# A change to a kernel

A Trainium2 kernel in Tile. Each change is traced through the code before it is run; then its result is given, and at the end why.

## The inputs

From the reference program:

~~~python
kernel_name = 'mk_hybrid_d2_jaxref_r8_4ea434'
~~~

The reference program's inputs, by name, type and shape:

~~~text
L0_attn_a_x: float32 [2, 1024, 128]
L0_attn_a_qkv_w: float32 [384, 128]
L0_attn_a_qkv_b: float32 [384]
L0_attn_a_out_w: float32 [128, 128]
L0_attn_a_out_b: float32 [128]
L0_attn_b_W_in: float32 [256, 128]
L0_attn_b_b_in: float32 [256]
L0_attn_b_W_s: float32 [128, 128]
L0_attn_b_b_s: float32 [128]
L0_attn_b_W_o: float32 [128, 128]
L0_attn_b_b_o: float32 [128]
L0_ffn_w_gate: int32 [384, 128]
L0_ffn_w_up: int32 [384, 128]
L0_ffn_w_down: int32 [128, 384]
L1_attn_a_W_q: float32 [128, 128]
L1_attn_a_W_k: float32 [128, 128]
L1_attn_a_W_v: float32 [128, 128]
L1_attn_a_W_o: float32 [128, 128]
L1_attn_a_W_down_kv: float32 [128, 32]
L1_attn_a_W_up_k: float32 [32, 128]
L1_attn_a_W_up_v: float32 [32, 128]
L1_attn_b_in_proj_w: float32 [560, 128]
L1_attn_b_conv_w: float32 [128, 1, 4]
L1_attn_b_conv_b: float32 [128]
L1_attn_b_out_proj_w: float32 [128, 144]
L1_attn_b_ln_g: float32 [128]
L1_attn_b_ln_b: float32 [128]
L1_attn_b_gn_g: float32 [128]
L1_attn_b_gn_b: float32 [128]
L1_attn_b_A_log: float32 [128, 16]
L1_attn_b_D: float32 [128]
L1_ffn_w1_w: float32 [512, 128]
L1_ffn_w1_s: float32 [512]
L1_ffn_w2_w: float32 [512, 128]
L1_ffn_w2_s: float32 [512]
L1_ffn_h1_w: float32 [512, 512]
L1_ffn_h1_s: float32 [512]
L1_ffn_h2_w: float32 [512, 512]
L1_ffn_h2_s: float32 [512]
L1_ffn_w3_w: float32 [128, 512]
L1_ffn_w3_s: float32 [128]
~~~

## The kernel

This version passes the check below. Parts that the changes do not touch are left out, as marked.

~~~python
import math
from contextlib import ExitStack
import numpy as np
import concourse.bacc as bacc
import concourse.bass as bass
import concourse.tile as tile
from concourse import bass_utils, mybir
from concourse._compat import with_exitstack
# ... lines 9 to 14 stand in the diff
B = 2
S = 1024
D = 128
P = 128
NT = S // P
H = 16
HD = 8
HALF = S // 2
FF0 = 384
FF1 = 512
DL = 32
DS = 16
KW = 4
EPS = 1e-5
# ... lines 29 to 37 stand in the diff
R_QKVB, R_OUTB, R_BO, R_W3S = 0, 384, 512, 640
N_ROWS = 768
@with_exitstack
def network(ctx: ExitStack, tc: tile.TileContext, i: dict, out: bass.AP):
    nc = tc.nc
    const = ctx.enter_context(tc.tile_pool(name="const", bufs=1))
    work = ctx.enter_context(tc.tile_pool(name="work", bufs=2))
    small = ctx.enter_context(tc.tile_pool(name="small", bufs=2))
    psum = ctx.enter_context(tc.tile_pool(name="psum", bufs=2, space=bass.MemoryType.PSUM))
    serial = [0]
    def name(what):
# ... lines 49 to 58 stand in the diff
    def mid(what):
        return psum.tile([P, 512], F32, tag="mid", name=name(what))
    def acc(what):
        return psum.tile([P, 512], F32, tag="acc", name=name(what))
    def flat(t):
        return t.rearrange("p a b -> p (a b)")
    X = []
    for b in range(B):
        xb = const.tile([P, NT, D], F32, name=f"x_{b}")
        for g in range(2):
# ... lines 69 to 73 left out
    def load(key, shape, engine, dtype=F32):
        t = const.tile(shape, dtype, name=key)
        engine.dma_start(out=t, in_=i[key])
        return t
    w0a = load("w0a", [P, 512], nc.scalar)
    rows = const.tile([P, N_ROWS], F32, name="rows")
    nc.scalar.dma_start(out=rows, in_=i["rows"].partition_broadcast(P))
    cols = load("cols", [P, N_COLS], nc.scalar)
    w0i = work.tile([P, 9 * P], I32, tag="w16", name="w0i", bufs=4)
    nc.gpsimd.dma_start(out=w0i, in_=i["w0ffn"])
    w0b = load("w0b", [P, 512], nc.gpsimd)
    w1a = load("w1a", [P, 544], nc.gpsimd)
# ... lines 86 to 92 stand in the diff
    make_identity(nc, ident)
    eps = const.tile([P, 1], F32, name="eps")
    nc.vector.memset(eps, EPS)
    band = const.tile([P, len(OFFSETS), NQ], F32, name="band")
# ... lines 97 to 106 stand in the diff
        out=m44, in_=m44, pattern=[[-HD, 4], [-32, 4]], compare_op=ALU.is_ge, fill=0.0,
        base=0, channel_multiplier=1,
    )
    nc.gpsimd.affine_select(
        out=m44, in_=m44, pattern=[[HD, 4], [32, 4]], compare_op=ALU.is_ge, fill=0.0,
        base=HD - 1, channel_multiplier=-1,
# ... lines 113 to 122 stand in the diff
        for t in range(NT):
# ... lines 124 to 133 stand in the diff
                y[:, t, :], x[:, t, :], mv[:, t, 0:1], rstd[:, t : t + 1], ALU.subtract, ALU.mult
            )
        return y
    def transposed(x, write):
        for g in range(2):
            ps = mid("tr")
            for t in range(4):
                nc.tensor.transpose(ps[:, t * P : (t + 1) * P], x[:, 4 * g + t, :], ident)
            write(g, ps)
    def features(x, what):
        t = w4([P, S], what)
        def write(g, ps):
            if g:
                nc.vector.tensor_copy(t[:, 512:], ps)
            else:
                nc.scalar.copy(t[:, :512], ps)
        transposed(x, write)
        return t
    def project(w, x, rows_out=P, more=()):
        ps = big("proj")
        pairs = [(w, x), *more]
        for h in range(2):
            for n, (a, c) in enumerate(pairs):
                nc.tensor.matmul(
                    ps[:rows_out, h, :], a, c[:, h * 512 : (h + 1) * 512],
                    start=n == 0, stop=n == len(pairs) - 1,
                )
        return ps
    def to_tokens(pairs, write):
        for g in range(2):
            ps = mid("tok")
            for t in range(4):
                at = slice((4 * g + t) * P, (4 * g + t + 1) * P)
                for n, (a, w) in enumerate(pairs):
                    nc.tensor.matmul(
                        ps[:, t * P : (t + 1) * P], a[:, at], w,
                        start=n == 0, stop=n == len(pairs) - 1,
                    )
            write(g, ps.rearrange("p (t d) -> p t d", d=D))
    def add_to(x):
        def write(g, ps):
            xs = x[:, 4 * g : 4 * g + 4, :]
            nc.vector.tensor_tensor(xs, xs, ps, ALU.add)
        return write
    def masked(side, dst, ps, j):
        if side:
            nc.scalar.activation(dst, ps, AF.Copy, scale=mask4[:, j : j + 1])
        else:
            nc.vector.tensor_scalar(dst, ps, mask4[:, j : j + 1], None, ALU.mult)
    def row(r, n=NT):
        return rows[:, r : r + D].unsqueeze(1).to_broadcast([P, n, D])
    def dilated(b):
        x = X[b]
        xn = layernorm(x, "xn")
        nc.gpsimd.tensor_tensor(x, x, row(R_OUTB), ALU.add)
        xp = w4([P, 2, HALF], "xp")
        def write(g, ps):
            src = ps.rearrange("p (t r) -> p r t", r=2)
            dst = xp[:, :, g * 256 : (g + 1) * 256]
            if g:
                nc.vector.tensor_copy(dst, src)
# ... lines 195 to 202 stand in the diff
                nc.tensor.matmul(
# ... lines 204 to 226 stand in the diff
            for part in range(2):
# ... lines 228 to 234 stand in the diff
                else:
                    for j in range(4):
# ... lines 237 to 300 stand in the diff
        nc.gpsimd.tensor_scalar(
            w0f[:, c * FF0 : (c + 1) * FF0], w0i[:, c * FF0 : (c + 1) * FF0], 1.0 / 127.0, None, ALU.mult
        )
    def ffn0(b):
        x = X[b]
        xT = features(layernorm(x, "xn"), "xT")
        h = w16([P, 3, S], "h")
        for c in range(3):
            pg = project(w0f[:, c * P : (c + 1) * P], xT)
            g = w4([P, S], "g")
# ... lines 311 to 316 left out
    def recurrence(b):
        x = X[b]
        xn = layernorm(x, "xn")
        nc.gpsimd.tensor_tensor(x, x, xn, ALU.add)
        nc.gpsimd.tensor_tensor(x, x, row(R_BO), ALU.add)
        xT = features(xn, "xT")
        pg = project(w0b[:, 0:128], xT)
        g = w4([P, S], "gate")
        nc.scalar.activation(g, flat(pg), AF.Sigmoid, bias=col(C_BIN))
        pv = project(w0b[:, 128:256], xT)
        val = w4([P, S], "val")
        nc.vector.tensor_scalar(val, flat(pv), col(C_BIN + 1), None, ALU.add)
        a = w4([P, S], "a")
        nc.vector.tensor_scalar(a, g, -1.0, 1.0, ALU.mult, ALU.add)
        psv = project(w0b[:, 256:384], val)
        sv = w4([P, S], "sv")
        nc.scalar.activation(sv, flat(psv), AF.Tanh, bias=col(C_BS))
        bb = w4([P, S], "bb")
        nc.vector.tensor_tensor(bb, g, sv, ALU.mult)
# ... lines 336 to 451 stand in the diff
        h0 = w16([P, 4, S], "h0")
        for c in range(4):
            p1 = project(w1f[:, c * P : (c + 1) * P], xT)
            t = w4([P, S], "silu")
            nc.scalar.activation(t, flat(p1), AF.Silu, scale=col(C_S1 + c))
            p2 = project(w1f[:, FF1 + c * P : FF1 + (c + 1) * P], xT)
            nc.vector.scalar_tensor_tensor(
                h0[:, c, :], flat(p2), col(C_S2 + c), t, ALU.mult, ALU.mult
            )
        for base, scale in ((1024, C_H1), (3072, C_H2)):
            h1 = w16([P, 4, S], "h1")
            for c in range(4):
                pairs = [
                    (w1f[:, base + k * FF1 + c * P : base + k * FF1 + (c + 1) * P], h0[:, k, :])
                    for k in range(4)
                ]
# ... lines 468 to 479 stand in the diff
    gmean = const.tile([P, 8, 16], F32, name="gmean")
    nc.vector.memset(gmean, 1.0 / 16.0)
    nc.gpsimd.affine_select(
        out=gmean, in_=gmean, pattern=[[-16, 8], [0, 16]], compare_op=ALU.is_ge, fill=0.0,
        base=0, channel_multiplier=1,
    )
    nc.gpsimd.affine_select(
        out=gmean, in_=gmean, pattern=[[16, 8], [0, 16]], compare_op=ALU.is_ge, fill=0.0,
# ... lines 488 to 499 stand in the diff
        nc.gpsimd.tensor_tensor(x, x, u, ALU.add)
        hn = layernorm(u, "hn")
        hT = w4([P, S], "hT")
        def write(g, ps):
            nc.vector.tensor_scalar(
                hT[:, g * 512 : (g + 1) * 512], ps, col(C_LNG), col(C_LNB), ALU.mult, ALU.add
# ... lines 506 to 512 stand in the diff
        zs = w4([P, S], "zs")
        nc.scalar.activation(zs, flat(pz), AF.Silu)
        xc = w4([P, S], "xc")
        nc.vector.tensor_scalar(xc, xs[:, :S], col(C_CW), None, ALU.mult)
# ... lines 517 to 528 stand in the diff
        e = w4([P, S], "e")
        nc.scalar.activation(e, dt, AF.Abs)
        nc.vector.tensor_scalar(dt, dt, 0.0, None, ALU.max)
        nc.scalar.activation(e, e, AF.Exp, scale=-1.0)
        w = w4([P, S], "w")
        nc.vector.tensor_scalar(w, e, 1.0, None, ALU.add)
        lw = w4([P, S], "lw")
        nc.scalar.activation(lw, w, AF.Ln)
        nc.vector.scalar_tensor_tensor(w, w, 1.0, e, ALU.subtract, ALU.subtract)
        nc.gpsimd.tensor_tensor(dt, dt, lw, ALU.add)
# ... lines 539 to 583 stand in the diff
        gv = sm([P, 1], "gn_v")
# ... lines 585 to 596 stand in the diff
        to_tokens([(y, w1b[:, 560:688]), (ss, w1bs), (hT, w1b[:, 384:512])], add_to(x))
    def store(b):
        for g in range(2):
            nc.sync.dma_start(
# ... lines 601 to 609 stand in the diff
    n, m = w.shape[0] // P, w.shape[1]
# ... lines 611 to 620 stand in the diff
        "w0a": np.concatenate([v[a0 + "qkv_w"].T, v[a0 + "out_w"].T], 1),
        "w0ffn": np.concatenate(
            [v[f0 + "w_gate"].T, v[f0 + "w_up"].T, _stacked(v[f0 + "w_down"].T)], 1
        ),
# ... lines 625 to 632 stand in the diff
        ),
        "cols": np.concatenate(
            [_columns(v[b0 + "b_in"]), _columns(v[b0 + "b_s"]), v[b1 + "conv_w"].reshape(D, KW)]
            + [_columns(v[b1 + k]) for k in ("conv_b", "ln_g", "ln_b", "gn_g", "gn_b", "D")]
            + [v[b1 + "A_log"]]
            + [_columns(v[f1 + k]) for k in ("w1_s", "w2_s", "h1_s", "h2_s")], 1
        ),
        "rows": np.concatenate(
            [v[a0 + "qkv_b"], v[a0 + "out_b"], v[b0 + "b_o"], v[f1 + "w3_s"]]
# ... lines 642 to 654 left out
~~~

## The check

Each version is built for the chip and then run in the instruction-level simulator with its race detector on. The run must end, and the outputs must be finite and agree with the reference within bounds. A version can fail by a data race, a semaphore race, a deadlock, NaN or inf, wrong values, a read of memory that it has not written, or a refusal by the build. The simulator fills memory that was never written with NaN and refuses most reads of bytes that still belong to an earlier tile. Tile gives a tile its slot at its first write; tiles of one tag take their slots in the order in which the code first writes them, while other ready work may be reordered; a deadlock over slots is found when the kernel is built. The race detector takes semaphore waits and drains, with what follows from them, as order. Queue order serves between TensorE's matmuls and transposes, except in the row-tile case below; on another engine it does not order a compute instruction's write after an earlier compute instruction's read, whatever the distance. It also counts as data races, when nothing orders them, two engines on one PSUM bank and 32-partition quadrant, reads included; two matmuls from different row tiles of one tiling mode into one bank and quadrant; and two Pool instructions in which different Q7 cores both read or both write the same 16 partitions, the cores being counted from each operand's start partition. A wait on an engine's compute instruction covers its earlier compute instructions. Most reads of SBUF or PSUM bytes last written under another tensor's name are refused, padding included.

## Change 1, to the kernel above

~~~diff
--- before.py
+++ after.py
@@ -9,6 +9,8 @@
 from concourse.masks import make_identity
 F32 = mybir.dt.float32
 I32 = mybir.dt.int32
+F32R = mybir.dt.float32r
+BF16 = mybir.dt.bfloat16
 AF = mybir.ActivationFunctionType
 ALU = mybir.AluOpType
 AX = mybir.AxisListType
@@ -29,9 +31,11 @@
 QK_EPS = 1e-6
 WIN = 8
 LOWEST = -3.0e38
-BLOCKS = [(q0, min(104, HALF - q0), min(max(q0 - WIN, 0), HALF - P)) for q0 in range(0, HALF, 104)]
+LEAD = 12
+MAGIC = 0x5F3759DF
+NQ, NKEY = 48, 64
+BLOCKS = [(q0, min(NQ, HALF - q0), min(max(q0 - WIN, 0), HALF - NKEY)) for q0 in range(0, HALF, NQ)]
 OFFSETS = sorted({q0 - k0 for q0, _, k0 in BLOCKS})
-NQ = 104
 C_BIN, C_BS, C_CW, C_CB, C_LNG, C_LNB, C_GNG, C_GNB, C_D, C_ALOG, C_S1, C_S2, C_H1, C_H2 = (
     0, 2, 3, 7, 8, 9, 10, 11, 12, 13, 29, 33, 37, 41)
 N_COLS = 45
@@ -49,10 +53,10 @@
         serial[0] += 1
         return f"{what}_{serial[0]}"
     def w4(shape, what):
-        return work.tile(shape, F32, tag="w4", name=name(what), bufs=16)
+        return work.tile(shape, F32, tag="w4", name=name(what), bufs=12)
     def w16(shape, what):
         return work.tile(shape, F32, tag="w16", name=name(what), bufs=4)
-    def sm(shape, what, bufs=2):
+    def sm(shape, what, bufs=1):
         return small.tile(shape, F32, tag=what, name=name(what), bufs=bufs)
     def big(what):
         return psum.tile([P, 2, 512], F32, tag="big", name=name(what))
@@ -86,7 +90,8 @@
     w1up = load("w1up", [DL, 256], nc.gpsimd)
     w1f = load("w1ffn", [P, 5632], nc.sync)
     w1b = load("w1b", [P, 688], nc.gpsimd)
-    w1bs = load("w1bs", [DS, D], nc.gpsimd)
+    w1bs = load("w1bs", [P, D], nc.gpsimd)
+    w1g = load("w1g", [P, 192], nc.gpsimd)
     def col(c, n=1):
         return cols[:, c : c + n]
     ident = const.tile([P, P], F32, name="ident")
@@ -97,10 +102,12 @@
     nc.vector.memset(band, 1.0)
     for m, off in enumerate(OFFSETS):
         for sign in (1, -1):
-            nc.gpsimd.affine_select(
-                out=band[:, m, :], in_=band[:, m, :], pattern=[[-sign, NQ]],
-                compare_op=ALU.is_ge, fill=0.0, base=WIN - sign * off, channel_multiplier=sign,
-            )
+            for r in range(2):
+                at = band[NKEY * r : NKEY * (r + 1), m, :]
+                nc.gpsimd.affine_select(
+                    out=at, in_=at, pattern=[[-sign, NQ]], compare_op=ALU.is_ge, fill=0.0,
+                    base=WIN - sign * off, channel_multiplier=sign,
+                )
     m44 = const.tile([P, 4, 4], F32, name="m44")
     nc.vector.memset(m44, 1.0)
     nc.gpsimd.affine_select(
@@ -113,10 +120,31 @@
     )
     mask4 = const.tile([P, 4], F32, name="mask4")
     nc.vector.tensor_reduce(mask4, m44, AX.X, ALU.add)
-    hones = const.tile([P, 4, 32], F32, name="hones")
-    nc.vector.memset(hones, 0.0)
-    for j in range(4):
-        nc.vector.memset(hones[:, j, j * HD : (j + 1) * HD], 1.0)
+    spare = {}
+    for n in sorted({nq for _, nq, _ in BLOCKS}):
+        spare[n] = const.tile([1, 2, NKEY], F32, name=f"spare_{n}")
+        nc.vector.memset(spare[n], 0.0)
+        nc.vector.memset(spare[n][:, :, n:], 1.0)
+    unit = const.tile([1, H * (HD + 1)], F32, name="unit")
+    nc.vector.memset(unit, 1.0)
+    vds0 = []
+    for k in range(3):
+        vd = const.tile([P, H, HD + 1], F32, name=f"vd0_{k}")
+        nc.vector.memset(vd, 1.0)
+        vds0.append(vd)
+    def rsqrt(var, n):
+        v = sm([P, n], "rs_v", 2)
+        nc.vector.tensor_scalar(v, var, EPS, None, ALU.add)
+        t = sm([P, n], "rs_t", 2)
+        y = sm([P, n], "rs_y", 2)
+        nc.vector.tensor_scalar(t.bitcast(I32), v.bitcast(I32), 1, None, ALU.logical_shift_right)
+        nc.vector.tensor_scalar(y.bitcast(I32), t.bitcast(I32), -1, MAGIC, ALU.mult, ALU.add)
+        nc.vector.tensor_scalar(v, v, -0.5, None, ALU.mult)
+        for _ in range(4):
+            nc.vector.tensor_tensor(t, y, y, ALU.mult)
+            nc.vector.tensor_tensor(t, t, v, ALU.mult)
+            nc.vector.scalar_tensor_tensor(y, t, 1.5, y, ALU.add, ALU.mult)
+        return y
     def layernorm(x, what):
         st = sm([P, NT, 6], "ln_st")
         mv = sm([P, NT, 2], "ln_mv")
@@ -124,10 +152,7 @@
             nc.vector.bn_stats(st[:, t, :], x[:, t, :])
         for t in range(NT):
             nc.vector.bn_aggr(mv[:, t, :], st[:, t, :])
-        std = sm([P, NT], "ln_std")
-        nc.scalar.activation(std, mv[:, :, 1], AF.Sqrt, bias=eps)
-        rstd = sm([P, NT], "ln_rstd")
-        nc.vector.reciprocal(rstd, std)
+        rstd = rsqrt(mv[:, :, 1], NT)
         y = w4([P, NT, D], what)
         for t in range(NT):
             nc.vector.tensor_scalar(
@@ -195,8 +220,8 @@
             else:
                 nc.scalar.copy(dst, src)
         transposed(xn, write)
-        qk = w16([P, 2, 4, 256], "qk")
-        n2 = sm([P, 2, 4, 32], "n2", 1)
+        qk = [w4([P, 4, 256], "qk") for _ in range(2)]
+        n2 = sm([P, 2, 4, 32], "n2")
         for r in range(2):
             for t in range(4):
                 ps = mid("qk")
@@ -204,23 +229,23 @@
                     ps[:, :256], xp[:, r, t * P : (t + 1) * P], w0a[:, :256], start=True, stop=True
                 )
                 nc.vector.tensor_tensor(
-                    qk[:, r, t, :], ps[:, :256], rows[:, R_QKVB : R_QKVB + 256], ALU.add
-                )
-                sq = sm([P, 256], "sq", 2)
-                nc.scalar.activation(sq, qk[:, r, t, :], AF.Square)
-                nc.vector.tensor_reduce(
-                    n2[:, r, t, :], sq.rearrange("p (h e) -> p h e", e=HD), AX.X, ALU.add
-                )
-        norm = sm([P, 2, 4, 32], "norm", 1)
+                    qk[r][:, t, :], ps[:, :256], rows[:, R_QKVB : R_QKVB + 256], ALU.add
+                )
+            sq = w4([P, 4, 256], "sq")
+            nc.scalar.activation(sq, qk[r], AF.Square)
+            nc.vector.tensor_reduce(
+                n2[:, r], sq.rearrange("p t (h e) -> p t h e", e=HD), AX.X, ALU.add
+            )
+        norm = sm([P, 2, 4, 32], "norm")
         nc.scalar.activation(norm, n2, AF.Sqrt)
         nc.vector.tensor_scalar(norm, norm, QK_EPS, None, ALU.add)
-        rnorm = sm([P, 2, 4, 32], "rnorm", 1)
+        rnorm = sm([P, 2, 4, 32], "rnorm")
         nc.vector.reciprocal(rnorm, norm)
         kT = w4([P, 2, HALF], "kT")
         qd = w16([P, 4, 2, HALF], "qd")
         for r in range(2):
             for t in range(4):
-                z = qk[:, r, t, :].rearrange("p (h e) -> p h e", e=HD)
+                z = qk[r][:, t, :].rearrange("p (h e) -> p h e", e=HD)
                 nc.gpsimd.tensor_tensor(
                     z, z, rnorm[:, r, t, :].unsqueeze(2).to_broadcast([P, 32, HD]), ALU.mult
                 )
@@ -228,7 +253,7 @@
                 ps = mid("qkT")
                 for t in range(4):
                     nc.tensor.transpose(
-                        ps[:, t * P : (t + 1) * P], qk[:, r, t, part * P : (part + 1) * P], ident
+                        ps[:, t * P : (t + 1) * P], qk[r][:, t, part * P : (part + 1) * P], ident
                     )
                 if part:
                     nc.scalar.copy(kT[:, r, :], ps)
@@ -237,64 +262,73 @@
                         masked(r, qd[:, j, r, :], ps, j)
         oT = w4([P, S], "oT")
         oTr = oT.rearrange("p (t r) -> p r t", r=2)
-        held = {}
-        def scores(r, q0, nq, k0):
+        def scores(n, q0, nq, k0):
             pv = mid("v")
-            nc.tensor.matmul(
-                pv[:, :D], xp[:, r, k0 : k0 + P], w0a[:, 256:384], start=True, stop=True
-            )
-            vd = w4([P, 4, 4, 32], "vd")
-            nc.gpsimd.memset(vd, 0.0)
-            bias = rows[:, R_QKVB + 256 : R_QKVB + 384].rearrange("p (g j e) -> p g j e", j=4, e=HD)
-            for j in range(4):
-                nc.vector.tensor_tensor(
-                    vd[:, :, j, j * HD : (j + 1) * HD],
-                    pv[:, :D].rearrange("p (g j e) -> p g j e", j=4, e=HD)[:, :, j, :],
-                    bias[:, :, j, :], ALU.add,
-                )
-            pe = w16([P, H, NQ], "pe")
-            for pair in range(2):
-                sc = big("sc")
-                for u in range(2):
-                    g = 2 * pair + u
+            for r in range(2):
+                nc.tensor.matmul(
+                    pv[NKEY * r : NKEY * (r + 1), :D], xp[:, r, k0 : k0 + NKEY], w0a[:, 256:384],
+                    start=True, stop=True,
+                )
+            vd = vds0[n % 3]
+            nc.vector.tensor_tensor(
+                vd[:, :, :HD], pv[:, :D].rearrange("p (h e) -> p h e", e=HD),
+                rows[:, R_QKVB + 256 : R_QKVB + 384].rearrange("p (h e) -> p h e", e=HD), ALU.add,
+            )
+            sc = big("sc")
+            for g in range(4):
+                for r in range(2):
+                    at = sc[NKEY * r : NKEY * (r + 1), g // 2, (g % 2) * 4 * nq : (g % 2 + 1) * 4 * nq]
                     nc.tensor.matmul(
-                        sc[:, u, : 4 * nq].rearrange("p (j q) -> p j q", j=4),
-                        kT[32 * g : 32 * g + 32, r, k0 : k0 + P],
+                        at.rearrange("p (j q) -> p j q", j=4),
+                        kT[32 * g : 32 * g + 32, r, k0 : k0 + NKEY],
                         qd[32 * g : 32 * g + 32, :, r, q0 : q0 + nq],
                         start=True, stop=True,
                     )
-                nc.scalar.activation(
-                    pe[:, 8 * pair : 8 * pair + 8, :nq].rearrange("p (u j) q -> p u j q", u=2),
-                    sc[:, :, : 4 * nq].rearrange("p u (j q) -> p u j q", j=4),
-                    AF.Exp,
-                )
+            pe = w4([P, H, NQ], "pe")
+            nc.scalar.activation(
+                pe[:, :, :nq].rearrange("p (u h) q -> p u h q", u=2),
+                sc[:, :, : 8 * nq].rearrange("p u (h q) -> p u h q", q=nq), AF.Exp,
+            )
             m = OFFSETS.index(q0 - k0)
-            for eng, h0, h1 in ((nc.vector, 0, 5), (nc.gpsimd, 5, 8), (nc.vector, 8, 16)):
+            for eng, h0, h1 in ((nc.vector, 0, 10), (nc.gpsimd, 10, 16)):
                 eng.tensor_tensor(
                     pe[:, h0:h1, :nq], pe[:, h0:h1, :nq],
                     band[:, m, :nq].unsqueeze(1).to_broadcast([P, h1 - h0, nq]), ALU.mult,
                 )
-            held[r, q0] = vd, pe
-        def values(r, q0, nq, k0):
-            vd, pe = held.pop((r, q0))
+            return vd, pe
+        def values(q0, nq, vd, pe):
             po = acc("av")
-            for ones in (False, True):
-                for g in range(4):
-                    for j in range(4):
-                        nc.tensor.matmul(
-                            po[32 * g : 32 * g + 32, 256 * ones : 256 * ones + nq],
-                            hones[:, j, :] if ones else vd[:, g, j, :],
-                            pe[:, 4 * g + j, :nq], start=j == 0, stop=j == 3,
-                        )
-            rden = sm([P, NQ], "rden")
-            nc.vector.reciprocal(rden[:, :nq], po[:, 256 : 256 + nq])
-            nc.vector.tensor_tensor(oTr[:, r, q0 : q0 + nq], po[:, :nq], rden[:, :nq], ALU.mult)
-        steps = [(r, *block) for r in range(2) for block in BLOCKS]
-        for n, at in enumerate(steps):
-            scores(*at)
-            if n:
-                values(*steps[n - 1])
-        values(*steps[-1])
+            w = HD + 1
+            nc.tensor.matmul(
+                po[:, : H * w], spare[nq].rearrange("o r q -> o (r q)"), unit,
+                start=True, stop=False, skip_group_check=True,
+            )
+            for h in range(H):
+                for r in range(2):
+                    nc.tensor.matmul(
+                        po[NKEY * r : NKEY * r + nq, h * w : (h + 1) * w],
+                        pe[NKEY * r : NKEY * (r + 1), h, :nq], vd[NKEY * r : NKEY * (r + 1), h, :],
+                        start=False, stop=True, skip_group_check=True,
+                    )
+            pn = po[:, : H * w].rearrange("p (h e) -> p h e", e=w)
+            rden = sm([P, H], "rden0", 2)
+            nc.vector.reciprocal(rden, pn[:, :, HD])
+            ot = sm([P, H, HD], "ot", 2)
+            nc.vector.tensor_tensor(
+                ot, pn[:, :, :HD], rden.unsqueeze(2).to_broadcast([P, H, HD]), ALU.mult
+            )
+            ps = mid("oT")
+            nc.tensor.transpose(ps[:, :P], ot.rearrange("p h e -> p (h e)"), ident)
+            nc.scalar.copy(
+                oTr[:, :, q0 : q0 + nq], ps[:, :P].rearrange("p (r q) -> p r q", r=2)[:, :, :nq]
+            )
+        held = None
+        for n, (q0, nq, k0) in enumerate(BLOCKS):
+            now = (q0, nq, *scores(n, q0, nq, k0))
+            if held:
+                values(*held)
+            held = now
+        values(*held)
         to_tokens([(oT, w0a[:, 384:512])], add_to(x))
     w0f = const.tile([P, 9 * P], F32, name="w0f")
     for c in range(3):
@@ -336,116 +370,231 @@
         h = w4([P, S], "hs")
         nc.vector.tensor_tensor_scan(h, a, bb, 0.0, ALU.mult, ALU.add)
         to_tokens([(h, w0b[:, 384:512])], add_to(x))
-    NU = 2 * S - P
-    decay = const.tile([P, NU], F32, name="decay")
+    grow = const.tile([P, 2, S], F32, name="grow")
     nc.gpsimd.iota(
-        decay, pattern=[[1, NU]], base=-(S - P), channel_multiplier=-1,
+        grow[:, 0, :], pattern=[[1, S]], base=-HALF, channel_multiplier=0,
         allow_small_or_imprecise_dtypes=True,
     )
-    nc.scalar.activation(decay, decay, AF.Abs)
-    nc.scalar.activation(decay, decay, AF.Exp, scale=-0.01)
-    def full_attention(b):
-        x = X[b]
-        xT = features(layernorm(x, "xn"), "xT")
-        pq = project(w1a[:, 0:128], xT)
-        qT = w4([P, S], "qT")
-        nc.scalar.copy(qT, flat(pq))
-        pkv = project(w1a[:, 128:256], xT, more=[(w1a[:, 256:384], xT)])
-        kv = w4([P, S], "kv")
-        nc.vector.tensor_copy(kv, flat(pkv))
-        pl = project(w1a[:, 512:544], kv, rows_out=DL)
-        lat = w4([DL, S], "lat")
-        nc.scalar.copy(lat, flat(pl[:DL]))
-        pk = project(w1up[:, 0:128], lat)
-        kd = w16([P, 4, S], "kd")
-        for u in range(2):
-            for j in range(4):
-                masked(u, kd[:, j, u * 512 : (u + 1) * 512], pk[:, u, :], j)
-        vd = w16([P, NT, 4, 4, 32], "vd")
-        nc.gpsimd.memset(vd, 0.0)
-        def write(n, ps):
-            src = ps.rearrange("p t (g j e) -> p t g j e", j=4, e=HD)
-            for j in range(4):
-                dst = vd[:, 4 * n : 4 * n + 4, :, j, j * HD : (j + 1) * HD]
-                nc.vector.tensor_copy(dst, src[:, :, :, j, :])
-        to_tokens([(lat, w1up[:, 128:256])], write)
-        den, out_ps, weights, tails = {}, {}, {}, []
-        def scores(qb, h):
-            g, j = h % 4, h // 4
-            if h == 0:
-                den[qb] = sm([P, H], "den")
-            sc = big("sc")
-            for u in range(2):
+    nc.scalar.activation(grow[:, 1, :], grow[:, 0, :], AF.Exp, scale=-0.01)
+    nc.scalar.activation(grow[:, 0, :], grow[:, 0, :], AF.Exp, scale=0.01)
+    NU = 2 * S - P
+    fix = const.tile([P, NU], F32, name="fix")
+    nc.gpsimd.iota(
+        fix, pattern=[[1, NU]], base=-(S - P), channel_multiplier=-1,
+        allow_small_or_imprecise_dtypes=True,
+    )
+    nc.vector.tensor_scalar(fix, fix, 0.0, None, ALU.max)
+    nc.scalar.activation(fix, fix, AF.Exp, scale=-0.02)
+    wkv = const.tile([P, P], F32, name="wkv")
+    nc.gpsimd.tensor_tensor(wkv, w1a[:, 128:256], w1a[:, 256:384], ALU.add)
+    W = HD + 1
+    vds = []
+    for b in range(B):
+        vd = const.tile([P, NT, (H - 1) * W + 32], F32, name=f"vd_{b}")
+        nc.gpsimd.memset(vd, 1.0)
+        vds.append(vd)
+    ones = w4([32, S], "ones")
+    nc.gpsimd.memset(ones, 1.0)
+    dram = ctx.enter_context(tc.tile_pool(name="dram", bufs=1, space=bass.MemoryType.DRAM))
+    NK = 34
+    split = [
+        [dram.tile([H, NK, S], F32, name=f"split_{b}_{k}") for k in range(4)] for b in range(B)
+    ]
+    for b in range(B):
+        for k in (2, 3):
+            nc.sync.dma_start(out=split[b][k][:, 32:34, :], in_=ones)
+    def full_attention():
+        def prepare(b):
+            x = X[b]
+            xT = features(layernorm(x, "xn"), "xT")
+            def parts(ps, side, form, scale):
+                t = w4([P, S], "scaled")
+                nc.vector.scalar_tensor_tensor(
+                    t, flat(ps), scale, grow[:, form ^ side ^ 1, :], ALU.mult, ALU.mult
+                )
+                hi = w4([P, S], "hi")
+                nc.scalar.copy(hi.bitcast(F32R), t)
+                lo = w4([P, S], "lo")
+                nc.gpsimd.tensor_tensor(lo.bitcast(F32R), t, hi, ALU.subtract)
+                dst = split[b][2 * side + form]
+                for k, part in enumerate((hi, lo, hi, lo) if side else (hi, hi, lo, lo)):
+                    nc.sync.dma_start(out=dst[:, 8 * k : 8 * k + 8, :], in_=part)
+            pq = project(w1a[:, 0:128], xT)
+            parts(pq, 0, 0, 1.0 / math.sqrt(D))
+            pkv = project(wkv, xT)
+            kv = w4([P, S], "kv")
+            nc.vector.tensor_copy(kv, flat(pkv))
+            pl = project(w1a[:, 512:544], kv, rows_out=DL)
+            lat = w4([DL, S], "lat")
+            nc.scalar.copy(lat, flat(pl[:DL]))
+            pk = project(w1up[:, 0:128], lat)
+            parts(pk, 1, 0, 1.0)
+            parts(pq, 0, 1, 1.0 / math.sqrt(D))
+            parts(pk, 1, 1, 1.0)
+            def write(n, ps):
+                v = vds[b][:, 4 * n : 4 * n + 4, : H * W].rearrange("p t (h e) -> p t h e", e=W)
+                nc.vector.tensor_copy(v[:, :, :, :HD], ps.rearrange("p t (h e) -> p t h e", e=HD))
+            to_tokens([(lat, w1up[:, 128:256])], write)
+        held = {}
+        def fetch(b, pair):
+            t = w16([P, 2, 2, S], "qk")
+            for form in range(2):
+                for side in range(2):
+                    n = NK if side else 32
+                    for c in range(2):
+                        nc.sync.dma_start(
+                            out=t[64 * c : 64 * c + n, form, side, :],
+                            in_=split[b][2 * side + form][2 * pair + c, :n],
+                        )
+            held[b, pair] = t, sm([P, 2, 2, NT], "m2", 3)
+        def rows_of(t, form, side, c, n, at, cols):
+            return t[64 * c : 64 * c + n, form, side, at : at + cols].bitcast(F32R)
+        def maxima(b, pair, c, t, half):
+            qk, m2 = held[b, pair]
+            ps = mid("sc")
+            nc.tensor.matmul(
+                ps, rows_of(qk, 0, 0, c, 32, t * P, P), rows_of(qk, 0, 1, c, 32, half * 512, 512),
+                start=True, stop=True,
+            )
+            junk = work.tile([P, 512], BF16, tag="junk", name=name("junk"), bufs=2)
+            at = S - P - t * P + half * 512
+            nc.vector.tensor_tensor_reduce(
+                out=junk, in0=ps, in1=fix[:, at : at + 512], scale=1.0, scalar=LOWEST,
+                op0=ALU.mult, op1=ALU.max, accum_out=m2[:, half, c, t : t + 1],
+            )
+        def shift(b, pair):
+            qk, m2 = held[b, pair]
+            m = sm([P, 2 * NT], "m", 2)
+            nc.vector.tensor_tensor(
+                m, m2[:, 0].rearrange("p c t -> p (c t)"), m2[:, 1].rearrange("p c t -> p (c t)"),
+                ALU.max,
+            )
+            ps = mid("mT")
+            nc.tensor.transpose(ps[: 2 * NT, :P], m, ident)
+            hl = sm([2 * NT, 2, P], "mhl", 2)
+            nc.scalar.activation(hl[:, 0, :].bitcast(F32R), ps[: 2 * NT, :P], AF.Copy, scale=-1.0)
+            nc.vector.scalar_tensor_tensor(
+                hl[:, 1, :].bitcast(F32R), ps[: 2 * NT, :P], -1.0, hl[:, 0, :],
+                ALU.mult, ALU.subtract,
+            )
+            for form in (1, 0):
+                for c in range(2):
+                    for part in range(2):
+                        r = 64 * c + 32 + part
+                        nc.sync.dma_start(
+                            out=qk[r : r + 1, form, 0, :].rearrange("o (t n) -> o t n", n=P),
+                            in_=hl[NT * c : NT * c + NT, part, :],
+                        )
+        def weights(b, pair, kb, c, half):
+            qk, _ = held[b, pair]
+            sc = flat(big("sc"))
+            q0 = half * 512
+            d = min(max(kb * P - q0, 0), 512)
+            cuts = [(1, 0, d, 0), (0, d, 512 - d, d)]
+            diagonal = q0 <= kb * P < q0 + 512
+            if diagonal:
+                cuts.append((1, d, P, 512))
+            for form, at, n, to in cuts:
+                if n:
+                    nc.tensor.matmul(
+                        sc[:, to : to + n], rows_of(qk, form, 1, c, NK, kb * P, P),
+                        rows_of(qk, form, 0, c, NK, q0 + at, n), start=True, stop=True,
+                    )
+            n = 512 + P * diagonal
+            pe = w4([P, S], "pe")
+            nc.scalar.activation(pe[:, :n], sc[:, :n], AF.Exp)
+            if diagonal:
+                here, there = pe[:, d : d + P], pe[:, 512 : 512 + P]
+                nc.gpsimd.affine_select(
+                    out=here, in_=here, pattern=[[1, P]], compare_op=ALU.is_ge, fill=0.0,
+                    base=0, channel_multiplier=-1,
+                )
+                nc.gpsimd.affine_select(
+                    out=there, in_=there, pattern=[[-1, P]], compare_op=ALU.is_ge, fill=0.0,
+                    base=-1, channel_multiplier=1,
+                )
+                nc.gpsimd.tensor_tensor(here, here, there, ALU.add)
+            return pe
+        sums, outs = {}, {}
+        def values(b, pair, kb, pes):
+            if kb == 0:
+                sums[b, pair] = acc("o")
+            po = sums[b, pair]
+            for k, pe in enumerate(pes):
+                at = (2 * pair + k // 2) * W
                 nc.tensor.matmul(
-                    sc[:, u, :],
-                    qT[32 * g : 32 * g + 32, qb * P : (qb + 1) * P],
-                    kd[32 * g : 32 * g + 32, j, u * 512 : (u + 1) * 512],
-                    start=True, stop=True,
-                )
-            y = w4([P, S], "y")
-            top = sm([P, 1], "top", 4)
-            u0 = S - P - qb * P
-            nc.vector.tensor_tensor_reduce(
-                out=y, in0=flat(sc), in1=decay[:, u0 : u0 + S], scale=1.0 / math.sqrt(D),
-                scalar=LOWEST, op0=ALU.mult, op1=ALU.max, accum_out=top,
-            )
-            ntop = sm([P, 1], "ntop", 4)
-            nc.gpsimd.tensor_scalar(ntop, top, -1.0, None, ALU.mult)
-            pe = w4([P, S], "pe")
-            nc.scalar.activation(pe, y, AF.Exp, bias=ntop, accum_out=den[qb][:, 4 * g + j : 4 * g + j + 1])
-            weights[qb, h] = pe
-        def values(qb, h):
-            g, j = h % 4, h // 4
-            pe = weights.pop((qb, h))
-            if h == 0:
-                out_ps[qb] = acc("o")
-            pt = w4([P, NT, P], "pt")
-            for u in range(2):
-                ps = mid("pT")
-                for t in range(4):
-                    at = (4 * u + t) * P
-                    nc.tensor.transpose(ps[:, t * P : (t + 1) * P], pe[:, at : at + P], ident)
-                dst = flat(pt[:, 4 * u : 4 * u + 4, :])
-                if u:
-                    nc.scalar.copy(dst, ps)
-                else:
-                    nc.vector.tensor_copy(dst, ps)
-            for t in range(NT):
-                nc.tensor.matmul(
-                    out_ps[qb][32 * g : 32 * g + 32, :P], vd[:, t, g, j, :], pt[:, t, :],
-                    start=j == 0 and t == 0, stop=j == 3 and t == NT - 1,
-                )
-            if h == H - 1:
-                finish(qb)
-        def finish(qb):
-            po = out_ps.pop(qb)
-            rden = sm([P, H], "rden")
-            nc.vector.reciprocal(rden, den.pop(qb))
-            spread = sm([P, H, HD], "spread")
-            nc.vector.tensor_copy(spread, rden.unsqueeze(2).to_broadcast([P, H, HD]))
-            rb = sm([P, P], "rb")
-            oT = sm([P, P], "oTs")
-            def sums():
-                nc.tensor.transpose(po[:, P : 2 * P], spread.rearrange("p h e -> p (h e)"), ident)
-                nc.scalar.copy(rb, po[:, P : 2 * P])
-            def divide():
-                nc.vector.tensor_tensor(oT, rb, po[:, :P], ALU.mult)
-            def outwards():
-                nc.tensor.matmul(po[:, 2 * P : 3 * P], oT, w1a[:, 384:512], start=True, stop=True)
-                nc.vector.tensor_tensor(x[:, qb, :], x[:, qb, :], po[:, 2 * P : 3 * P], ALU.add)
-            tails.extend([sums, divide, outwards])
-        steps = [(qb, h) for qb in range(NT) for h in range(H)]
-        late = 2
-        for n, at in enumerate(steps):
-            scores(*at)
-            if tails:
-                tails.pop(0)()
-            if n >= late:
-                values(*steps[n - late])
-        for at in steps[-late:]:
-            values(*at)
-        for step in tails:
-            step()
+                    po[32 * k : 32 * k + 32, :], vds[b][:, kb, at : at + 32], pe[:, :512],
+                    start=kb == 0, stop=kb == NT - 1,
+                )
+            if kb == NT - 1:
+                finish(b, pair)
+        def finish(b, pair):
+            po = sums.pop((b, pair))
+            if pair == 0:
+                outs[b] = w4([P, NT, D], "att")
+            o = outs[b]
+            ev = w4([P, 512], "ev")
+            nc.scalar.copy(ev, po)
+            ps = mid("oT")
+            for t in range(4):
+                nc.tensor.transpose(ps[:, t * P : (t + 1) * P], ev[:, t * P : (t + 1) * P], ident)
+            pt = ps.rearrange("p (t k e) -> p t k e", t=4, k=4)
+            rden = sm([P, 4, 4], "rden", 2)
+            nc.vector.reciprocal(rden, pt[:, :, :, HD])
+            for half in range(2):
+                dst = o[:, 4 * half : 4 * half + 4, 16 * pair : 16 * pair + 16]
+                nc.vector.tensor_tensor(
+                    dst.rearrange("p t (c e) -> p t c e", e=HD), pt[:, :, half::2, :HD],
+                    rden[:, :, half::2].unsqueeze(3).to_broadcast([P, 4, 2, HD]), ALU.mult,
+                )
+            if pair == 7:
+                for half in range(2):
+                    ps = mid("oTT")
+                    for t in range(4):
+                        nc.tensor.transpose(
+                            ps[:, t * P : (t + 1) * P], o[:, 4 * half + t, :], ident
+                        )
+                    oT = w4([P, 512], "oT")
+                    nc.scalar.copy(oT, ps)
+                    ps = mid("tok")
+                    for t in range(4):
+                        nc.tensor.matmul(
+                            ps[:, t * P : (t + 1) * P], oT[:, t * P : (t + 1) * P],
+                            w1a[:, 384:512], start=True, stop=True,
+                        )
+                    add_to(X[b])(half, ps.rearrange("p (t d) -> p t d", d=D))
+        pairs = [(b, pair) for b in range(B) for pair in range(8)]
+        units = [
+            (at, c, t, half)
+            for at in pairs for c in range(2) for t in range(NT) for half in range(2)
+        ]
+        def ahead(n):
+            for _ in range(n):
+                if not units:
+                    return
+                at, *u = units.pop(0)
+                if at not in held:
+                    if at[1] == 0 and at[0]:
+                        prepare(at[0])
+                    fetch(*at)
+                maxima(*at, *u)
+                if not units or units[0][0] != at:
+                    shift(*at)
+        prepare(0)
+        ahead(32 + LEAD)
+        late = None
+        for at in pairs:
+            for kb in range(NT):
+                pes = []
+                for k in range(4):
+                    ahead(1)
+                    pes.append(weights(*at, kb, k // 2, k % 2))
+                if late:
+                    values(*late)
+                late = (*at, kb, pes)
+        values(*late)
+    w3 = w1f[:, 5120:].rearrange("p (k d) -> p k d", d=D)
+    nc.gpsimd.tensor_tensor(w3, w3, row(R_W3S, 4), ALU.mult)
     def ffn1(b):
         x = X[b]
         xT = features(layernorm(x, "xn"), "xT")
@@ -468,12 +617,9 @@
                 ps = project(*pairs[0], more=pairs[1:])
                 nc.scalar.activation(h1[:, c, :], flat(ps), AF.Gelu, scale=col(scale + c))
             h0 = h1
-        def write(g, ps):
-            t = sm([P, 4, D], "w3o", 2)
-            nc.vector.tensor_tensor(t, ps, row(R_W3S, 4), ALU.mult)
-            xs = x[:, 4 * g : 4 * g + 4, :]
-            nc.gpsimd.tensor_tensor(xs, xs, t, ALU.add)
-        to_tokens([(h0[:, k, :], w1f[:, 5120 + k * P : 5120 + (k + 1) * P]) for k in range(4)], write)
+        to_tokens(
+            [(h0[:, k, :], w1f[:, 5120 + k * P : 5120 + (k + 1) * P]) for k in range(4)], add_to(x)
+        )
     A = const.tile([P, DS], F32, name="A")
     nc.scalar.activation(A, col(C_ALOG, DS), AF.Exp)
     nc.vector.tensor_scalar(A, A, -1.0, None, ALU.mult)
@@ -488,12 +634,18 @@
         base=15, channel_multiplier=-1,
     )
     gm = gmean.rearrange("p a b -> p (a b)")
-    cmean = const.tile([P, DS, DS], F32, name="cmean")
-    nc.vector.memset(cmean, 1.0 / D)
+    cmean = const.tile([P, 4, 32], F32, name="cmean")
+    nc.vector.memset(cmean, 0.0)
+    for k in range(4):
+        nc.vector.memset(cmean[:, k, k : k + 1], 1.0 / D)
+    pick2 = const.tile([2 * 32, 2, 32], F32, name="pick2")
+    nc.vector.memset(pick2, 1.0)
     nc.gpsimd.affine_select(
-        out=cmean, in_=cmean, pattern=[[1, DS], [-1, DS]], compare_op=ALU.is_equal, fill=0.0,
-        base=0, channel_multiplier=0,
+        out=pick2, in_=pick2, pattern=[[32, 2], [1, 32]], compare_op=ALU.is_equal, fill=0.0,
+        base=0, channel_multiplier=-1,
     )
+    pick = const.tile([2 * 32, 32], F32R, name="pick")
+    nc.vector.tensor_tensor(pick, pick2[:, 0, :], pick2[:, 1, :], ALU.add)
     def state_space(b):
         x = X[b]
         u = layernorm(x, "xn")
@@ -506,7 +658,7 @@
             )
         transposed(hn, write)
         px = project(w1b[:, 0:128], hT)
-        xs = small.tile([P, KW - 1 + S], F32, tag="xs", name=name("xs"), bufs=1)
+        xs = w16([P, KW - 1 + S], "xs")
         nc.gpsimd.memset(xs[:, : KW - 1], 0.0)
         nc.vector.tensor_copy(xs[:, KW - 1 :], flat(px))
         pz = project(w1b[:, 128:256], hT)
@@ -517,12 +669,15 @@
         for k in range(1, KW):
             nc.vector.scalar_tensor_tensor(xc, xs[:, k : k + S], col(C_CW + k), xc, ALU.mult, ALU.add)
         nc.scalar.activation(xc, xc, AF.Silu, bias=col(C_CB))
-        pg = project(w1b[:, 544:560], hT, rows_out=DS)
-        sg = w4([DS, S], "sg")
-        nc.scalar.activation(sg, flat(pg[:DS]), AF.Sigmoid)
-        pbc = project(w1b[:, 512:544], hT, rows_out=2 * DS)
-        bc = w4([2 * DS, S], "bc")
-        nc.vector.tensor_copy(bc, flat(pbc[: 2 * DS]))
+        pg = project(w1g[:, 0:128], hT)
+        sg = w4([P, S], "sg")
+        nc.scalar.activation(sg, flat(pg), AF.Sigmoid)
+        pbc = project(w1g[:, 128:192], hT, rows_out=4 * DS)
+        bc = w4([4 * DS, S], "bc")
+        nc.scalar.copy(bc.bitcast(F32R), flat(pbc[: 4 * DS]))
+        nc.vector.tensor_tensor(
+            bc[2 * DS :].bitcast(F32R), flat(pbc[2 * DS : 4 * DS]), bc[2 * DS :], ALU.subtract
+        )
         pdt = project(w1b[:, 256:384], hT)
         dt = w4([P, S], "dt")
         nc.scalar.copy(dt, flat(pdt))
@@ -539,45 +694,50 @@
         nc.gpsimd.tensor_tensor(dt, dt, w, ALU.subtract)
         dx = w4([P, S], "dx")
         nc.vector.tensor_tensor(dx, dt, xc, ALU.mult)
-        pick = w16([2 * DS, 2 * DS, P], "pick")
-        nc.gpsimd.memset(pick, 1.0)
-        nc.gpsimd.affine_select(
-            out=pick, in_=pick, pattern=[[1, 2 * DS], [0, P]], compare_op=ALU.is_equal, fill=0.0,
-            base=0, channel_multiplier=-1,
-        )
-        y = w4([P, S], "ys")
-        mean_ps = [mid("mean"), mid("mean")]
-        for n in range(DS):
-            pb = project(pick[:, n, :], bc)
-            da = w4([P, S], "da")
-            nc.scalar.activation(da, dt, AF.Exp, scale=A[:, n : n + 1])
-            db = w4([P, S], "db")
-            nc.vector.tensor_tensor(db, dx, flat(pb), ALU.mult)
-            h = w4([P, S], "hs")
-            nc.vector.tensor_tensor_scan(h, da, db, 0.0, ALU.mult, ALU.add)
-            pc = project(pick[:, DS + n, :], bc)
+        def row_of(n):
+            ps = big("row")
             for half in range(2):
                 nc.tensor.matmul(
-                    mean_ps[half][:DS, :], cmean[:, n, :], h[:, half * 512 : (half + 1) * 512],
-                    start=n == 0, stop=n == DS - 1,
-                )
-            if n == 0:
-                nc.vector.tensor_tensor(y, h, flat(pc), ALU.mult)
-            else:
-                hc = w4([P, S], "hc")
-                nc.vector.tensor_tensor(hc, h, flat(pc), ALU.mult)
-                nc.gpsimd.tensor_tensor(y, y, hc, ALU.add)
-        ss = w4([DS, S], "ss")
+                    ps[:, half, :], pick[:, n : n + 1].to_broadcast([4 * DS, P]),
+                    bc[:, half * 512 : (half + 1) * 512].bitcast(F32R), start=True, stop=True,
+                )
+            return flat(ps)
+        y = w4([P, S], "ys")
+        mean_ps = [acc("mean"), acc("mean")]
+        for k in range(4):
+            hs = []
+            for c in range(4):
+                n = 4 * k + c
+                da = w4([P, S], "da")
+                nc.scalar.activation(da, dt, AF.Exp, scale=A[:, n : n + 1])
+                db = w4([P, S], "db")
+                nc.vector.tensor_tensor(db, dx, row_of(n), ALU.mult)
+                h = w4([P, S], "hs")
+                nc.vector.tensor_tensor_scan(h, da, db, 0.0, ALU.mult, ALU.add)
+                hs.append(h)
+                if n == 0:
+                    nc.vector.tensor_tensor(y, h, row_of(DS + n), ALU.mult)
+                else:
+                    hc = w4([P, S], "hc")
+                    nc.vector.tensor_tensor(hc, h, row_of(DS + n), ALU.mult)
+                    nc.gpsimd.tensor_tensor(y, y, hc, ALU.add)
+            for half in range(2):
+                for c in range(4):
+                    nc.tensor.matmul(
+                        mean_ps[half][32 * c : 32 * c + 32, :], cmean[:, k, :],
+                        hs[c][:, half * 512 : (half + 1) * 512], start=k == 0, stop=k == 3,
+                    )
+        ss = w4([P, S], "ss")
         for half in range(2):
             at = slice(half * 512, (half + 1) * 512)
-            nc.vector.tensor_tensor(ss[:, at], sg[:, at], mean_ps[half][:DS, :], ALU.mult)
+            nc.vector.tensor_tensor(ss[:, at], sg[:, at], mean_ps[half], ALU.mult)
         nc.vector.scalar_tensor_tensor(y, xc, col(C_D), y, ALU.mult, ALU.add)
         st = sm([P, 2, 6], "gn_st")
         for half in range(2):
             nc.vector.bn_stats(st[:, half, :], y[:, half * 512 : (half + 1) * 512])
         mv = sm([P, 2], "gn_mv")
         nc.vector.bn_aggr(mv, st)
-        pm = acc("gm")
+        pm = mid("gm")
         nc.tensor.matmul(pm[:, 0:1], gm, mv[:, 0:1], start=True, stop=True)
         gmu = sm([P, 1], "gn_mu")
         nc.vector.tensor_copy(gmu, pm[:, 0:1])
@@ -585,12 +745,9 @@
         nc.vector.tensor_tensor(gv, mv[:, 0:1], gmu, ALU.subtract)
         nc.vector.tensor_tensor(gv, gv, gv, ALU.mult)
         nc.vector.tensor_tensor(gv, gv, mv[:, 1:2], ALU.add)
-        pv = acc("gv")
+        pv = mid("gv")
         nc.tensor.matmul(pv[:, 0:1], gm, gv, start=True, stop=True)
-        gs = sm([P, 1], "gn_s")
-        nc.scalar.activation(gs, pv[:, 0:1], AF.Sqrt, bias=eps)
-        gr = sm([P, 1], "gn_r")
-        nc.vector.reciprocal(gr, gs)
+        gr = rsqrt(pv[:, 0:1], 1)
         nc.vector.tensor_tensor(gr, gr, col(C_GNG), ALU.mult)
         nc.vector.tensor_scalar(y, y, gmu, gr, ALU.subtract, ALU.mult)
         nc.vector.scalar_tensor_tensor(y, y, col(C_GNB), zs, ALU.add, ALU.mult)
@@ -601,9 +758,16 @@
                 out=out[b, g * 512 : (g + 1) * 512].rearrange("(t p) d -> p t d", p=P),
                 in_=X[b][:, 4 * g : 4 * g + 4, :],
             )
-    for stage in (dilated, ffn0, recurrence, ffn0, full_attention, ffn1, state_space, ffn1):
+    for stage in (dilated, ffn0, recurrence, ffn0):
         for b in range(B):
             stage(b)
+    full_attention()
+    ffn1(0)
+    state_space(0)
+    ffn1(1)
+    state_space(1)
+    ffn1(0)
+    ffn1(1)
     for b in range(B):
         store(b)
 def _stacked(w):
@@ -611,10 +775,15 @@
     return w.reshape(n, P, m).transpose(1, 0, 2).reshape(P, n * m)
 def _columns(v):
     return v.reshape(-1, P).T
+def _grouped(w):
+    out = np.zeros((w.shape[0], 4, 32), w.dtype)
+    out[:, :, :4] = w.reshape(-1, 4, 4).transpose(0, 2, 1)
+    return out.reshape(-1, P)
 def kernel(**v):
     v = {k: np.asarray(a) for k, a in v.items()}
     a0, b0, f0 = "L0_attn_a_", "L0_attn_b_", "L0_ffn_"
     a1, b1, f1 = "L1_attn_a_", "L1_attn_b_", "L1_ffn_"
+    in_proj = v[b1 + "in_proj_w"].T
     out_proj = v[b1 + "out_proj_w"].T
     given = {
         "x": v[a0 + "x"],
@@ -625,8 +794,9 @@
         "w0b": np.concatenate([v[b0 + "W_in"].T, v[b0 + "W_s"].T, v[b0 + "W_o"].T], 1),
         "w1a": np.concatenate([v[a1 + k] for k in ("W_q", "W_k", "W_v", "W_o", "W_down_kv")], 1),
         "w1up": np.concatenate([v[a1 + "W_up_k"], v[a1 + "W_up_v"]], 1),
-        "w1b": np.concatenate([v[b1 + "in_proj_w"].T, out_proj[:D]], 1),
-        "w1bs": out_proj[D:],
+        "w1b": np.concatenate([in_proj, out_proj[:D]], 1),
+        "w1bs": _grouped(out_proj[D:].T).T,
+        "w1g": np.concatenate([_grouped(in_proj[:, 4 * D + 2 * DS :])] + 2 * [in_proj[:, 4 * D : 4 * D + 2 * DS]], 1),
         "w1ffn": np.concatenate(
             [v[f1 + "w1_w"].T, v[f1 + "w2_w"].T]
             + [_stacked(v[f1 + k].T) for k in ("h1_w", "h2_w", "w3_w")], 1
~~~

### Trace

1. Hunks in order.
 - Types F32R, BF16; NQ 48, NKEY 64, new BLOCKS.
 - Tag `w4` goes from 16 to 12 buffers; `sm` defaults to 1.
 - `w1bs` becomes [128,128]; new `w1g` [128,192].
 - `band` is built in two 64-partition halves; new `spare`, `unit`, `vds0`; `rsqrt` on VectorE replaces Sqrt.
 - `dilated`: both parities stacked on partitions 0-63 and 64-127, one `big` tile for all heads, `acc` av, a transpose through `mid`.
 - Full attention rewritten: `grow`, `fix`, `wkv`, `vds`, DRAM `split`, F32R matmuls, `junk`, `mhl`.
 - `w3` is scaled in place; `ffn1` adds directly.
 - State space: `cmean`, `pick`, grouped means in `acc`, `xs` in `w16`.
 - Stage order and host packing.

2. Blocks. q0 = 0, 48, ..., 480. The first is (0,48,0), the middle (240,48,232), the last (480,32,448), since 512-64=448. OFFSETS = 0, 8, 32. The last block needs keys 472..511 for queries 480..511, all inside 448..511. For q0=240, keys 232..295 cover 240-8 to 287+8. The geometry closes.

3. Space in bytes per partition, padded to 32.
 - Const running total: x 8192, w0a 10240, rows 13312, cols 13504, w0b 15552, w1a 17728, w1up 18752, w1f 41280, w1b 44032, w1bs 44544, w1g 45312, ident 45824, eps 45856, band 46432, m44 and mask4 46528, spare 47552, unit 48128, vd0 49856, grow 58048, fix 65728, wkv 66240, vds 76928, w0f 81536, A 81600, gmean and cmean 82624, pick2 and pick 83008.
 - Work: 12×4096 + 4×16384 + 2048 = 116736.
 - Small: about 7520, made of layernorm and rsqrt 448, n2/norm/rnorm 3072, rden0 and ot 1152, m2 384, m 128, mhl 2048, rden 128, gn 160.
 - The total is 207264 against about 212,800, so it fits. PSUM: big 4, mid 2, acc 2, which is 8 banks.

4. `rsqrt`: v = var+eps, an integer seed, v = -0.5v, then `(t + 1.5) * y` four times. The fp32 rounding of MAGIC only shifts the seed slightly; four Newton steps absorb it. The shift is exact on raw bits. Closed.

5. Dilated `pv`: the parities write partitions 0-63 and 64-127 with K=128, so there is one row tile. `vds0[n % 3]` is a tracked const tile whose ninth column stays 1.

6. Dilated scores. The new output is
`at = sc[NKEY * r : NKEY * (r + 1), g // 2, (g % 2) * 4 * nq : (g % 2 + 1) * 4 * nq]`
with stationary `kT[32 * g : 32 * g + 32, r, k0 : k0 + NKEY]` and moving `qd[32 * g : 32 * g + 32, ...]`.
 First block, nq=48:
 - g=0, r=0: row tile 0, bank 0, partitions 0-63, columns 0-191.
 - g=0, r=1: row tile 0, bank 0, partitions 64-127.
 - g=1, r=0: row tile 32, bank 0, partitions 0-63, columns 192-383.
 - g=2 and g=3 do the same in bank 1 from row tiles 64 and 96.
 Shape and bank width are legal (384 ≤ 512 columns). Is row tile 0 ordered before row tile 32 in the same bank and quadrant?

7. The modes are equal: both have K=32 and M=64. The removed code used `sc[:, u, : 4 * nq]` with `g = 2 * pair + u`, so each bank of a tile got exactly one row tile; that separation is gone. Could a wait intervene? Both read the already finished `kT` and `qd` and write the same `sc`. Between them stands only the r=1 matmul of g=0, another TensorE instruction. The only reader of `sc` is the Exp, after g=3. No instruction of another engine waits on g=0 and is awaited by g=1, so only queue order is left. The Trainium skill's PSUM page states that different row tiles may not access one bank at the same time, that software must synchronise them, and that two such writes of one tiling mode raise the collision error; disjoint columns do not help. The check excepts row tiles from queue order. The suspicion stands: a conflict in block 0 and in every later block.

8. Dilated values. The K=1 `spare` matmul covers all 128 partitions with start=True; the rest use start=False. For r=0 the row tile is 0 and the output partitions 0-47; for r=1 the row tile is 64 and the output 64-111. Different quadrants, so these do not collide. `spare` has another row size, hence another mode. Rows nq..63 hold 1, so the reciprocal is finite. Closed.

9. Full attention rows. Side 1 has rows 0-31 from `parts` and rows 32-33 from `ones`; side 0 has rows 0-31 from DRAM and 32-33 from `shift`. All are written before `weights` reads NK=34 rows. c=0 and c=1 use row tiles 0 and 64, but each call has its own `mid` or `big` tile, and a slot passes on only after its reader. `values` uses K=128 into quadrants 32k. The last slice is at=15·9=135, ending at 167, the width of `vds`. Closed.

10. `w4` pressure. At `prepare(1)`: four late weights, up to three current, `outs[0]`, then xT, scaled, hi and lo make 12, with xn freed by its transposes.
 State space: hT, zs, xc, sg, bc, dt, dx and y are 8; at c=2, two kept h plus da, db and the new h make 13. Does this deadlock? The two mean matmuls of c=0 depend only on hs[0], `cmean` and `mean_ps`; they are ready work that can be scheduled before the third scan and free hs[0]. At c=3 the same goes for c=1. It is tight, but no cycle is shown.

11. State space data. `_grouped` puts n=4k+c at 32c+k, matching `mean_ps[half][32 * c : 32 * c + 32, :]` and column k of `cmean`. Padding rows have mean 0, so `ss` is 0 there. `pick` selects rows p and p-32, adding the high and low parts of `bc`. The values agree, and K=128 gives one row tile for the means.

12. Remaining risk: acceptance of the F32R views and of the [128,S] to [16,8,S] DMA shapes rests on builder behaviour that the lines do not show. Nothing printed makes them illegal. The w4 count of step 10 is only a possible deadlock. Step 6's conflict is present on every schedule, since nothing but queue order lies between the two row tiles. The forecast is a PSUM data race in the dilated score matmuls.

Verdict before the run: it fails with a data race (chance of passing: 22 in 100).

### Result

The version failed with a data race.

~~~text
PsumBankConflict: PSUM bank conflict (core 0): PE WRITE(sc_34_332) and the earlier PE WRITE(sc_34_332) both use PSUM bank 2, partitions 0-31, and nothing orders them: the earlier instruction is PE instruction #35 and engine PE is only synchronized with PE instructions through #34. PSUM collision: two Tensor Engine matmuls from different row tiles (stationary operands at SBUF partitions 0 and 32, tiling mode 32x64) write the same PSUM bank quadrant (partitions 0-63 and 0-63) without ordering. The PE array runs different row tiles of one tiling mode concurrently; on trn2 this is NRT error 1004 (PSUM_COLLISION) at 4 or more fp32 columns per matmul and silently wrong sums at 1-2 columns.
Prior Instruction I-333 :  PE Matmult out=[dt.float32@sc_34_332_set:[[1024, 64], [1, 192]]] in=[dt.float32@qd_27_288_set:[[4096, 32], [1024, 4], [1, 48]], dt.float32@kT_26_287_set:[[1024, 32], [1, 64]]] start_tensor_calc=True stop_tensor_calc=True tile_size=(32, 64) tile_position=(0, 0) 
Current Instruction I-335 :  PE Matmult out=[dt.float32@sc_34_332_set+192:[[1024, 64], [1, 192]]] in=[dt.float32@qd_27_288_set+131072:[[4096, 32], [1024, 4], [1, 48]], dt.float32@kT_26_287_set+32768:[[1024, 32], [1, 64]]] start_tensor_calc=True stop_tensor_calc=True tile_size=(32, 64) tile_position=(32, 0) 
~~~

## Trying a fix

Steps 6 and 7 found this: I-333 is g=0, r=0 at row tile 0, I-335 is g=1, r=0 at row tile 32, sharing bank 2 of `sc_34_332`. A repair must give each of the four row tiles its own bank, hence two `big` tiles.

~~~diff
--- before.py
+++ after.py
@@ -275,8 +275,8 @@
                 rows[:, R_QKVB + 256 : R_QKVB + 384].rearrange("p (h e) -> p h e", e=HD), ALU.add,
             )
-            sc = big("sc")
+            scs = [big("sc") for _ in range(2)]
             for g in range(4):
                 for r in range(2):
-                    at = sc[NKEY * r : NKEY * (r + 1), g // 2, (g % 2) * 4 * nq : (g % 2 + 1) * 4 * nq]
+                    at = scs[g // 2][NKEY * r : NKEY * (r + 1), g % 2, : 4 * nq]
                     nc.tensor.matmul(
                         at.rearrange("p (j q) -> p j q", j=4),
@@ -286,8 +286,9 @@
                     )
             pe = w4([P, H, NQ], "pe")
-            nc.scalar.activation(
-                pe[:, :, :nq].rearrange("p (u h) q -> p u h q", u=2),
-                sc[:, :, : 8 * nq].rearrange("p u (h q) -> p u h q", q=nq), AF.Exp,
-            )
+            for pair in range(2):
+                nc.scalar.activation(
+                    pe[:, 8 * pair : 8 * pair + 8, :nq].rearrange("p (u j) q -> p u j q", u=2),
+                    scs[pair][:, :, : 4 * nq].rearrange("p u (j q) -> p u j q", j=4), AF.Exp,
+                )
             m = OFFSETS.index(q0 - k0)
             for eng, h0, h1 in ((nc.vector, 0, 10), (nc.gpsimd, 10, 16)):
~~~

Each bank now takes one row tile g, with r=0 and r=1 in different quadrants. A slot passes to the next block only after its Exp, which orders the row tiles across blocks. Two tiles fill both `big` slots, so PSUM stays at 8 banks, and head 8*pair + 4*u + j is still 4*g + j. The main risk is a later fault that this race hid: the F32R views, or the 13th `w4` tile of step 10. Chance of passing: 57 in 100.

The patched version passed the check.

The run confirms the cure: within a block the score matmuls of different g no longer share a bank, and no second fault showed; the patched version was not run on a chip. "A repair must give each of the four row tiles its own bank" is too strong: a real wait, or operands spanning one row tile, would also serve. Given up are the one `big` tile for all heads and the slot it left free.

## Why change 1 failed

The deciding rule, in the stated check and the Trainium skill's PSUM page, is that different row tiles of one tiling mode may not write one bank and quadrant unordered; disjoint columns do not help. Before the change, `sc[:, u, : 4 * nq]` with `g = 2 * pair + u` protected these lines.

A chip would be harmed: 192 fp32 columns per matmul is above the 4 from which error 1004 was measured.

The trace in hindsight. The forecast was right, by the reported cause; steps 6 and 7 decided it.

Step 11 is false in "`pick` selects rows p and p-32": with base 0 and multiplier -1, column n selects rows n and n+32. Its conclusion, high plus low part of `bc`, holds. Step 10 counts too many tiles at `prepare(1)`: `ahead(32 + LEAD)` takes 44 units before the loop, so the first unit of b=1, after 256 others, is reached at pair 6, kb=5, k=0, where `pes` is still empty. Without the three current weights the tiles that it lists are 9, not 12.

The possible deadlock of step 10 and the F32R and DMA shape doubts of step 12 rested on scheduler or builder behaviour. The failing version was built and simulated as far as the race, and the patched version keeps those lines and passed, so the check does not object to them.

To carry over. When a change lets matmuls whose operands start at different 32-partition offsets write one PSUM bank, list row tile, tiling mode, bank and output quadrant for each, and look for a real wait wherever two row tiles of one tiling mode share a bank and quadrant.
